# A change to a kernel

A Trainium2 kernel in raw Bass. Each change is traced through the code before it is run; then its result is given, and at the end why.

## The inputs

From the reference program:

~~~python
kernel_name = 'mk_gnn_resnorm_d4_gnn_r16_f038f3'
~~~

The reference program's inputs, by name, type and shape:

~~~text
x: float32 [6250, 32]
src: int32 [200000]
dst: int32 [200000]
edge_attr_32: float32 [200000, 32]
edge_weight: float32 [200000]
L1_gnn_lin0_w: float32 [32, 32]
L1_gnn_lin0_b: float32 [32]
L1_gnn_en1_w: float32 [128, 32]
L1_gnn_en1_b: float32 [128]
L1_gnn_en2_w: float32 [1024, 128]
L1_gnn_en2_b: float32 [1024]
L1_gnn_conv_bias: float32 [32]
L1_gnn_gru_wih: float32 [96, 32]
L1_gnn_gru_whh: float32 [96, 32]
L1_gnn_gru_bih: float32 [96]
L1_gnn_gru_bhh: float32 [96]
L2_gnn_weight: float32 [32, 32]
L2_gnn_bias: float32 [32]
~~~

## The kernel

This version passes the check below. Parts that the changes do not touch are left out, as marked.

~~~python
from contextlib import ExitStack, contextmanager
import concourse.bass as bass
from concourse import mybir
from concourse.alu_op_type import AluOpType as ALU
F32 = mybir.dt.float32
BF16 = mybir.dt.bfloat16
F16 = mybir.dt.float16
I32 = mybir.dt.int32
U32 = mybir.dt.uint32
ACT = mybir.ActivationFunctionType
AX = mybir.AxisListType.X
P = 128
NODES, D, EDGES, K = 6250, 32, 200000, 128
EQ, ET = 125, 1600
NQ, NM = 98, 64
WN = 8
NC = NM // WN
NB, PW = 4, 16
HI, LO = 49, 16
NW = HI * LO
# ... lines 21 to 28 stand in the diff
GATE = 4 * D
META = 5
ROW = META + D
STEPS0, STEPS1, ALPHA, EPS = 3, 6, 0.9, 1e-5
ST, SBODIES = 16, 50
HT, HBODIES = 40, 20
RT = ET // 16
# ... lines 36 to 39 left out
def phase(nc, *names):
    with ExitStack() as ctx:
        sems = [ctx.enter_context(nc.semaphore(n)) for n in names]
        with nc.Block() as block:
            yield (block, *sems)
        nc.gpsimd.dma_reset()
        for s in sems:
            nc.gpsimd.sem_clear(s)
        nc.all_engine_barrier()
class Chain:
    def __init__(self, eng, sem, base=0):
        self.eng, self.sem, self.base, self.n = eng, sem, base, 0
    def __call__(self, ins):
# ... lines 53 to 64 stand in the diff
def hold(eng, sem):
    eng.sem_inc(sem, 1)
class Mem:
    pass
def load_nodes(sp, dst, dram, sem):
    sp.dma_start(dst[0:FULL, :], dram[0:FULL * NM, :].rearrange("(q m) f -> q (m f)", m=NM)).then_inc(sem, 16)
    sp.dma_start(dst[FULL:FULL + 1, 0:REST * D],
                 dram[FULL * NM:NODES, :].rearrange("(q m) f -> q (m f)", q=1)).then_inc(sem, 16)
# ... lines 73 to 75 left out
        def _(sp):
            sp.dma_start(m.src[:, :], src.rearrange("(q t) -> q t", t=ET)).then_inc(edges_in, 16)
            sp.dma_start(m.dst[:, :], dst.rearrange("(q t) -> q t", t=ET)).then_inc(edges_in, 16)
            sp.dma_start(m.wcol[:, :], weight.rearrange("(q t) -> q t", t=ET)).then_inc(edges_in, 16)
            sp.wait_ge(edges_in, 48)
        @block.gpsimd
        def _(pool):
            nc.gpsimd.iota(m.iota_i[:, :], [[1, NW]], base=0, channel_multiplier=0).then_inc(iotas, 1)
            nc.gpsimd.iota(m.pcol_i[:, :], [[1, 1]], base=0, channel_multiplier=1).then_inc(iotas, 1)
# ... lines 85 to 119 left out
def count_windows(nc, m):
    with phase(nc, "hots", "counted", "stored", "filled", "turned", "copied") as (
# ... lines 122 to 136 left out
        def _(pe):
            for k in range(8):
# ... lines 139 to 141 left out
                for j in range(4):
                    c = (k % 4) * 4 + j
                    mm = nc.tensor.transpose(m.ps_g[0:RT, k % 4, j * EQ:(j + 1) * EQ], digit[:, c * RT:(c + 1) * RT],
                                             m.ident[0:EQ, 0:EQ])
                mm.then_inc(turned, 1)
            for g in range(2):
                half = slice(g * P, (g + 1) * P)
                mm = nc.tensor.matmul(m.ps_count[:, half], m.zero_b[0:1, 0:HI], m.zero_b[0:1, 0:P],
                                      start=True, stop=False, skip_group_check=True)
            mm.then_inc(counted, 2)
            with pe.Fori(0, HBODIES) as i:
                for h in range(2):
                    pe.wait_ge(hots, i * 4 + h * 2 + 2)
                    for t in range(HT):
                        g = (h * HT + t) % ST
                        mm = nc.tensor.matmul(m.ps_count[:, g * LO:(g + 1) * LO], m.hot_hi[h][:, t, :],
                                              m.hot_lo[h][:, t, :], start=False, stop=False, skip_group_check=True)
                    mm.then_inc(counted, 1)
            for g in range(2):
                half = slice(g * P, (g + 1) * P)
                mm = nc.tensor.matmul(m.ps_count[:, half], m.zero_b[0:1, 0:HI], m.zero_b[0:1, 0:P],
# ... lines 163 to 165 left out
        def _(act):
            for k in range(8):
                act.wait_ge(turned, k + 1)
                nc.scalar.activation(m.rows_t[:, k, :], m.ps_g[0:RT, k % 4, 0:4 * EQ], ACT.Copy).then_inc(copied, 1)
# ... lines 170 to 184 left out
def place_windows(nc, m):
    with phase(nc, "placed", "scanned", "split_up", "numbered", "kept") as (
            block, placed, scanned, split_up, numbered, kept):
        @block.vector
        def _(dve):
# ... lines 190 to 200 left out
            dve.sem_inc(scanned, 1)
# ... lines 202 to 208 left out
            do(V.tensor_scalar_add(m.first[:, :], m.first[:, :], float(PAD)))
            for c in range(OC):
                do(V.tensor_scalar_add(m.tnum[:, :], m.pcol[:, :], float(OQ * c)))
                do(V.tensor_scalar(b[0:OQ, :], m.first[0:OQ, :], m.tnum[0:OQ, 0:1], None, ALU.is_le))
                do(V.tensor_reduce(m.begun[:, :], b[0:OQ, :], AX, ALU.add))
                do(V.tensor_tensor(m.row_of[:, c:c + 1], m.tnum[0:OQ, :], m.begun[:, :], ALU.subtract))
# ... lines 215 to 220 stand in the diff
                do(V.tensor_tensor(m.starts[:, g * LO:(g + 1) * LO], m.starts[:, (g - 1) * LO:g * LO],
                                   m.count[:, (g - 1) * LO:g * LO], ALU.add))
        @block.sync
        def _(sp):
            sp.wait_ge(scanned, 1)
            sp.dma_start(m.row_dram.unsqueeze(0), m.first_slot[0:1, :]).then_inc(split_up, 16)
# ... lines 227 to 237 stand in the diff
               "scat_a", "scat_b", "win_a", "win_b", "own", "win_ready", "held_sp", "held_pool") as (
            block, row_meta, hots, compared, based, added, taken, started, used, attr_a, attr_b, scat_a, scat_b,
            win_a, win_b, own, win_ready, held_sp, held_pool):
        attr_in, scattered, win_in = (attr_a, attr_b), (scat_a, scat_b), (win_a, win_b)
        @block.sync
        def _(sp):
            for i in peeled(sp, SBODIES):
                for h in range(2):
                    half = i * 2 + h
                    sp.wait_ge(compared, half * ST + ST)
                    hold(sp, held_sp)
                    sp.wait_ge(hots, half * 5 + 5)
                    hold(sp, held_sp)
                    part = bass.ds(half * ST * EQ, ST * EQ)
                    sp.dma_start(m.win_row[h], m.win_rows[part].unsqueeze(0).broadcast_to([EQ, ST * EQ])).then_inc(
                        win_in[h], 16)
                    sp.dma_start(m.whi_row[h], m.whi_rows[part].unsqueeze(0).broadcast_to([HI, ST * EQ])).then_inc(
# ... lines 255 to 257 left out
                    sp.dma_start(m.rows[h][:, :, META:ROW],
                                 attr_v[:, bass.ds(i * 2 * ST + h * ST, ST), :]).then_inc(attr_in[h], 16)
# ... lines 260 to 273 left out
        def _(dve):
# ... lines 275 to 297 left out
            def place(i, half, h):
# ... lines 299 to 329 left out
        def _(pe):
            mm = nc.tensor.matmul
# ... lines 332 to 335 left out
            with pe.Fori(0, SBODIES) as i:
                for h in range(2):
                    half = i * 2 + h
# ... lines 339 to 358 left out
        def _(act):
            with act.Fori(0, SBODIES) as i:
                for h in range(2):
                    act.wait_ge(added, i * 2 + h + 1)
                    nc.scalar.activation(m.start_sb[h], m.ps_start, ACT.Copy).then_inc(started, 1)
def unpack_rows(nc, m):
    slots_v = m.slots.rearrange("(s t) r -> s (t r)", t=TP)
    with phase(nc, "rows_a", "rows_b", "rows_c", "rows_d", "meta_kept", "masked", "degs", "deg_sb",
               "deg_out_a", "deg_out_b", "deg_out_c", "deg_out_d", "held_sp") as (block, *sems):
        rows_in, (meta_kept, masked, degs, deg_sb), deg_out, held_sp = sems[0:4], sems[4:8], sems[8:12], sems[12]
        @block.sync
        def _(sp):
            with sp.Fori(0, BODIES) as i:
                for h in range(L):
                    n = i * L + h
                    sp.wait_ge(meta_kept, n * 2 + 2)
                    hold(sp, held_sp)
                    sp.wait_ge(degs, n + 1)
                    hold(sp, held_sp)
                    sp.dma_start(m.rowin[h], slots_v[:, bass.ds(n * TC * ROW, TC * ROW)]).then_inc(rows_in[h], 16)
        @block.vector
        def _(dve):
            V = nc.vector
            dve.sem_inc(meta_kept, 2 * L)
            with dve.Fori(0, BODIES) as i:
                for h in range(L):
                    n = i * L + h
                    dve.wait_ge(rows_in[h], i * 16 + 16)
                    rows = m.rowin[h].rearrange("s (t r) -> s t r", r=ROW)
# ... lines 388 to 392 left out
                    V.tensor_tensor(m.mask[h], rows[:, :, 1].unsqueeze(2).broadcast_to([P, TC, WN]),
                                    m.node1[:, :].unsqueeze(1).broadcast_to([P, TC, WN]),
                                    ALU.is_equal).then_inc(masked, 1)
        @block.tensor
        def _(pe):
            pe.sem_inc(degs, L)
            with pe.Fori(0, BODIES) as i:
                for h in range(L):
                    n = i * L + h
                    rows = m.rowin[h].rearrange("s (t r) -> s t r", r=ROW)
                    pe.wait_ge(rows_in[h], i * 16 + 16)
                    pe.wait_ge(masked, n + 1)
# ... lines 405 to 410 left out
        def _(act):
            act.sem_inc(deg_sb, 2)
            for i in peeled(act, BODIES):
                for h in range(L):
# ... lines 415 to 417 left out
                    nc.scalar.activation(m.deg_s[h], m.ps_deg[h % 2], ACT.Copy).then_inc(deg_sb, 1)
                    act.wait_ge(deg_sb, n + 3)
                    act.dma_start(m.deg_dram[:, bass.ds(n * TC * WN, TC * WN)], m.deg_s[h]).then_inc(deg_out[h], 16)
# ... lines 421 to 428 stand in the diff
        @block.vector
        def _(dve):
            V = nc.vector
# ... lines 432 to 437 stand in the diff
                V.tensor_scalar(m.into[ch % 2], m.rows_f[0:OQ, :], m.row_of[:, ch:ch + 1], None,
                                ALU.is_equal).then_inc(placed, 1)
            dve.wait_ge(summed, OC)
            for b in range(4):
                V.tensor_copy(m.src_c[:, b * (JT // 4):(b + 1) * (JT // 4)],
                              m.ps_g[:, b, 0:JT // 4]).then_inc(moved, 1)
            dve.wait_ge(moved, 4)
        @block.tensor
        def _(pe):
            def turn_chunk(ch):
                if ch >= 2:
# ... lines 449 to 454 stand in the diff
                    turn_chunk(ch + 1)
                pe.wait_ge(turned_sb, ch + 1)
                pe.wait_ge(placed, ch + 1)
                for b in range(4):
                    mm = nc.tensor.matmul(m.ps_g[:, b, 0:JT // 4], m.src_turned[ch % 2],
                                          m.into[ch % 2][:, b * (JT // 4):(b + 1) * (JT // 4)],
                                          start=(ch == 0), stop=(ch == OC - 1))
                mm.then_inc(summed, 1)
        @block.scalar
        def _(act):
            for ch in range(OC):
                act.wait_ge(turned, ch + 1)
                if ch >= 2:
                    act.wait_ge(summed, ch - 1)
                nc.scalar.activation(m.src_turned[ch % 2], m.ps_s2[ch % 2][0:OQ, 0:P], ACT.Copy).then_inc(turned_sb, 1)
def owner_of(own, c):
    return own.rearrange("t (q c) -> t c q", c=NC)[:, c, :]
def own_tiles(nc, m, dve, own, named, used):
    for ch in range(OC):
        if ch >= 2:
            dve.wait_ge(used, ch - 1)
        nc.vector.tensor_scalar(own[ch % 2], m.iota[0:OQ, :], m.win_of[:, ch:ch + 1], None, ALU.is_equal).then_inc(named, 1)
def node_degrees(nc, m):
    with phase(nc, "deg_in", "named", "summed", "copied", "rooted", "own") as (
            block, deg_in, named, summed, copied, rooted, own):
        @block.sync
        def _(sp):
            for j in range(3):
                sp.dma_start(m.deg_t[:, :, j * WN:(j + 1) * WN],
                             m.deg_dram[j, :].rearrange("(ch t n) -> t ch n", t=OQ, n=WN)).then_inc(deg_in, 16)
        @block.tensor
        def _(pe):
            pe.wait_ge(deg_in, 48)
            for ch in range(OC):
                pe.wait_ge(named, ch + 1)
                for c in range(NC):
                    mm = nc.tensor.matmul(m.ps_degree[:, c * 3 * WN:(c + 1) * 3 * WN], owner_of(m.own_e[ch % 2], c),
                                          m.deg_t[:, ch, :], start=(ch == 0 and c == 0), stop=(ch == OC - 1),
                                          skip_group_check=True)
                mm.then_inc(summed, 1)
        @block.vector
        def _(dve):
# ... lines 497 to 499 left out
            dve.wait_ge(summed, OC)
# ... lines 501 to 508 left out
            dve.sem_inc(copied, 1)
# ... lines 510 to 514 left out
        def _(act):
            act.wait_ge(copied, 1)
            nc.scalar.activation(m.deg_w, m.deg_w, ACT.Sqrt, scale=2.0 ** 30).then_inc(rooted, 1)
            for x in (m.inv_self, m.inv_in, m.inv_out):
                nc.scalar.activation(x, x, ACT.Sqrt).then_inc(rooted, 1)
def rows_of_batch(nc, m, i, h, q):
    first = h * TC + q * TS
    table = bass.at_runtime_partition(m.row_at[0:1, first:first + TS], i)
    _, rows = nc.values_load_multi_w_load_instructions(
# ... lines 524 to 541 stand in the diff
                            f(i, i * L + h - lag, h - lag)
                        elif not is_first(i):
                            f(i - 1, i * L + h - lag, h - lag + L)
            if tail is not None:
                tail()
            for late in range(max(lag for _, lag in steps)):
                for f, lag in steps:
                    if lag > late:
                        h = L + late - lag
# ... lines 551 to 623 stand in the diff
            pe.sem_inc(summed, L)
            pe.sem_inc(folded, L)
# ... lines 626 to 632 stand in the diff
                    s = mm(m.ps_s[:, a, :, :], m.xs[h][:, a * P:(a + 1) * P], m.mask[h][:, 4 * a:4 * a + 4, :],
                           start=True, stop=True)
                s.then_inc(summed, 1)
            def group(matmuls, pair):
                for x in matmuls:
                    d, j = x // 4, x % 4
                    last = mm(m.ps_pj[D * j:D * (j + 1), :], m.en2[:, x, :], m.g[pair][:, x, :, :],
                              start=(d == 0), stop=(d == D // 4 - 1))
                return last
            def outer(i, n, h):
                pe.wait_ge(eh_in[h % 2], i * 32 + h // 2 * 16 + 16)
                for u in range(U):
                    if u % (U // 2) == 0:
                        pe.wait_ge(made, 2 * n + u // (U // 2) + 1 + 2 * L)
                    pe.wait_ge(g_sb, n * U + u + 1)
# ... lines 648 to 651 left out
                    o.then_inc(g_done, 1)
                    if is_first(i) and h < 2:
                        continue
                    if u == U // 2 - 1:
                        if h % 2 == 0:
                            pe.wait_ge(g_sb, n * U + 4)
                            pe.wait_ge(pj_sb, n + 2)
                        first = (h % 2) * D // 2
                        last = group(range(first, first + D // 2), 1 - h // 2)
                        if h % 2 == 1:
                            last.then_inc(grouped, 2)
            def last_group():
                pe.wait_ge(g_sb, BODIES * L * U + 4)
                pe.wait_ge(pj_sb, BODIES * L + 2)
                group(range(D), 1).then_inc(grouped, 2)
            def fold(i, n, h):
                pe.wait_ge(s_sb, n * 4 + 5)
                pe.wait_ge(pj_sb, n - h % 2 + 6)
                pe.wait_ge(out_sb, n + 1)
                mm(m.ps_out, m.pj[h // 2][:, (h % 2) * P:(h % 2 + 1) * P], m.fold, start=True, stop=False)
                mm(m.ps_out, m.s[h], after, start=False, stop=True).then_inc(folded, 1)
            skewed(pe, (fold, 4), (sum_rows, 0), (outer, 0), tail=last_group)
        @block.scalar
        def _(act):
            copy = ACT.Copy
            act.sem_inc(s_sb, 1)
            act.sem_inc(out_sb, 1)
            act.sem_inc(g_sb, 4)
            act.sem_inc(pj_sb, 4)
            def copy_sums(i, n, h):
                act.wait_ge(summed, n + 1 + L)
                act.wait_ge(folded, n + 1)
                for j in range(4):
# ... lines 685 to 696 stand in the diff
                act.wait_ge(grouped, n + 5)
                act.wait_ge(folded, n - 3 + L)
                nc.scalar.activation(m.pj[h // 2], m.ps_pj, copy).then_inc(pj_sb, 2)
            def store(i, n, h):
                act.wait_ge(folded, n + 1 + L)
                wait_after_first(act, stored[h], i * 16)
# ... lines 703 to 709 stand in the diff
    GT, GJ = 16 * TC, 16 * JC
    per = 2 if weight is not None else 1
    with phase(nc, "idx_a", "idx_b", "idx_c", "idx_d", "got_a", "got_b", "got_c", "got_d", "put_a", "put_b", "put_c",
               "put_d", "in_a", "in_b", "in_c", "in_d", "st_a", "st_b", "st_c", "st_d", "masked", "summed", "s_sb",
               "folded", "out_sb", "landed", "held_sp", "held_pool", "attr_a", "attr_b", "eh_a", "eh_b", "unpacked", "turned",
               "turned_sb", "encoded", "biased", "relu") as (block, *sems):
        idx_in, got, put, loaded, stored = (sems[4 * k:4 * k + 4] for k in range(5))
        masked, summed, s_sb, folded, out_sb, landed, held_sp, held_pool = sems[20:28]
        attr_in, eh_out, (unpacked, turned, turned_sb, encoded, biased, relu) = sems[28:30], sems[30:32], sems[32:38]
        slots_v = m.slots.rearrange("(s t) r -> s (t r)", t=TP)
        def skewed(eng, *steps, bodies=BODIES):
# ... lines 721 to 733 left out
        def _(pool):
            for i in peeled(pool, JBODIES):
                for h in range(L):
                    pool.wait_ge(idx_in[h], i * 16 + 16)
                    wait_after_first(pool, put[h], i * 16)
# ... lines 739 to 746 left out
        def _(act):
            def prefetch(i, n, h):
                wait_after_first(act, got[h], i * GJ)
                act.dma_start(m.idx[h], m.src_c[:, bass.ds(n * JC, JC)]).then_inc(idx_in[h], 16)
            def keep(i, n, h):
                act.wait_ge(got[h], i * GJ + GJ)
                act.dma_start(m.xg_dram[:, bass.ds(n * JC * D, JC * D)], m.xg[h]).then_inc(put[h], 16)
                act.wait_ge(put[h], i * 16 + 16)
                act.sem_inc(landed, 1)
            skewed(act, (prefetch, 0), (keep, 2), bodies=JBODIES)
        @block.sync
        def _(sp):
            def fetch(i, n, h):
                for q in range(2):
                    rows = rows_of_batch(nc, m, i, h, q)
# ... lines 762 to 769 left out
            def store(i, n, h):
# ... lines 771 to 792 left out
        def _(dve):
# ... lines 794 to 796 left out
            def meta(n, word):
                return m.meta_t[:, bass.ds(n * TC * 3, TC * 3)].rearrange("s (t r) -> s t r", r=3)[:, :, word]
# ... lines 799 to 806 left out
            def copy_sums(i, n, h):
                dve.wait_ge(summed, n + 1 + L)
                dve.wait_ge(folded, n + 1)
                for j in range(4):
                    rows = slice(D * j, D * (j + 1))
# ... lines 812 to 846 left out
        def _(pe):
            mm = nc.tensor.matmul
# ... lines 849 to 880 left out
def add_tiles(nc, m):
    with phase(nc, "parts_a", "parts_b", "parts_c", "parts_d", "named", "agg") as (block, *sems):
# ... lines 883 to 885 left out
        def _(sp):
            parts = m.part_dram.rearrange("(ch t n) o -> t ch (n o)", t=OQ, n=WN)
            for j in range(4):
                a, b = bounds[j], bounds[j + 1]
                sp.dma_start(m.parts[:, a:b, :], parts[:, a:b, :]).then_inc(parts_in[j], 16)
        @block.vector
        def _(dve):
            own_tiles(nc, m, dve, m.own_p, named, agg)
        @block.tensor
        def _(pe):
            for ch in range(OC):
                if ch in bounds:
                    pe.wait_ge(parts_in[bounds.index(ch)], 16)
                pe.wait_ge(named, ch + 1)
                for c in range(NC):
                    mm = nc.tensor.matmul(m.agg_of[c], owner_of(m.own_p[ch % 2], c), m.parts[:, ch, :],
                                          start=(ch == 0 and c % 2 == 0), stop=(ch == OC - 1),
                                          skip_group_check=True)
                mm.then_inc(agg, 1)
            pe.wait_ge(agg, OC)
def by_node(x, rows=NM):
    return x.unsqueeze(2).broadcast_to([NQ, rows, D])
def by_feature(x, rows=NM):
# ... lines 909 to 912 left out
    V = nc.vector
# ... lines 914 to 934 left out
        def _(dve):
            do = Chain(dve, cleared)
            for t in (m.x, m.en1, m.lin0, m.gru_i, m.gru_h):
                do(nc.vector.memset(t, 0.0))
# ... lines 939 to 946 left out
            def spread(x, rows, times):
                return x.unsqueeze(0).unsqueeze(0).broadcast_to([rows, times, x.shape[0]])
# ... lines 949 to 969 left out
        def _(dve):
            do = Chain(dve, own)
            V = nc.vector
            do(V.tensor_tensor(m.gate_b[:, 0:2 * D], m.bias_i[:, 0:2 * D], m.bias_h[:, 0:2 * D], ALU.add))
            do(V.tensor_copy(m.gate_b[:, 2 * D:3 * D], m.bias_i[:, 2 * D:3 * D]))
            do(V.tensor_copy(m.gate_b[:, 3 * D:GATE], m.bias_h[:, 2 * D:3 * D]))
# ... lines 976 to 979 left out
            def _(dve):
                do = Chain(dve, own)
                do(nc.vector.tensor_tensor(feats(m.y), feats(src), by_node(m.inv_w), ALU.mult))
                dve.sem_inc(ready, 1)
            @block.sync
            def _(sp):
                store_nodes(sp, m, m.y, ready, stored)
# ... lines 987 to 1004 left out
            def _(sp):
                store_nodes(sp, m, m.y, ready, stored)
# ... lines 1007 to 1015 left out
        def _(dve):
            layer_norm(nc, m, Chain(dve, own), to_act, from_act, m.x, m.h)
        @block.scalar
        def _(act):
            root_for_norm(nc, m, act, to_act, from_act)
def turn(nc, m, pe, x, out_i, turned, turned_sb):
    for c in range(NB):
# ... lines 1023 to 1025 left out
        for j in range(4):
            mm = nc.tensor.transpose(m.ps_s2[s % 2][:, j * NQ:(j + 1) * NQ], x[:, (4 * c + j) * P:(4 * c + j + 1) * P],
# ... lines 1028 to 1035 left out
def first_state(nc, m):
    with phase(nc, "turned", "turned_sb", "out_ps", "biased", "ready", "stored") as (
            block, turned, turned_sb, out_ps, biased, ready, stored):
        @block.tensor
        def _(pe):
            turn(nc, m, pe, m.x, 0, turned, turned_sb)
            pe.wait_ge(turned_sb, NB)
            for c in range(NB):
                for j in range(4):
                    mm = nc.tensor.matmul(m.agg[c][:, j * P:(j + 1) * P], m.turned_m[:, 4 * c + j, :], m.lin0,
                                          start=True, stop=True)
            mm.then_inc(out_ps, 1)
        @block.scalar
        def _(act):
            copy_turned(nc, m, act, m.turned_m, 0, turned, turned_sb)
            act.wait_ge(biased, NB)
            nc.scalar.activation(m.h, m.h, ACT.Relu).then_inc(ready, 1)
        @block.vector
        def _(dve):
            dve.wait_ge(out_ps, 1)
            for c in range(NB):
                nc.vector.tensor_tensor(feats(m.h[:, c * PW * D:(c + 1) * PW * D]), feats(m.agg[c]),
                                        by_feature(m.lin0_b, PW), ALU.add).then_inc(biased, 1)
        @block.sync
        def _(sp):
            store_nodes(sp, m, m.h, ready, stored)
# ... lines 1062 to 1112 left out
        def _(sp):
            store_nodes(sp, m, m.h, ready, stored)
# ... lines 1115 to 1124 left out
        def _(dve):
            Chain(dve, own)(nc.vector.tensor_tensor(feats(m.y), feats(m.x), by_node(by), ALU.mult))
            dve.sem_inc(ready, 1)
        @block.sync
        def _(sp):
            store_nodes(sp, m, m.y, ready, stored)
# ... lines 1131 to 1136 left out
        def _(dve):
            V = nc.vector
            do = Chain(dve, own)
            for c in range(NB):
                do(V.tensor_tensor(feats(m.h[:, c * PW * D:(c + 1) * PW * D]), feats(m.agg[c]),
                                   by_node(m.inv_in[:, c * PW:(c + 1) * PW], PW), ALU.mult))
            do(V.tensor_tensor(feats(m.h), feats(m.h), by_feature(m.b2), ALU.add))
            do(V.tensor_scalar_max(m.h, m.h, 0.0))
# ... lines 1145 to 1151 left out
        def _(dve):
            V = nc.vector
            do = Chain(dve, own)
            for c in range(NB):
                part = slice(c * PW * D, (c + 1) * PW * D)
                do(V.tensor_tensor(m.h[:, part], m.agg[c], m.y[:, part], ALU.add))
            do(V.tensor_tensor(feats(m.h), feats(m.h), by_node(m.inv_self), ALU.mult))
    norm_phase(nc, m)
def store_result(nc, m, out):
    with phase(nc, "stored") as (block, stored):
        @block.sync
        def _(sp):
            sp.dma_start(out[0:FULL * NM, :].rearrange("(q m) f -> q (m f)", m=NM),
                         m.x[0:FULL, :]).then_inc(stored, 16)
            sp.dma_start(out[FULL * NM:NODES, :].rearrange("(q m) f -> q (m f)", q=1),
                         m.x[FULL:FULL + 1, 0:REST * D]).then_inc(stored, 16)
            sp.wait_ge(stored, 32)
def build(nc, x, src, dst, attr, weight, w, out):
    m = Mem()
    with ExitStack() as whole:
        def make(stack):
            def sb(name, shape, dt=F32, halves=0):
                if halves:
                    return [stack.enter_context(nc.sbuf_tensor(f"sb_{name}{i}", shape, dt))[:] for i in range(halves)]
                return stack.enter_context(nc.sbuf_tensor(f"sb_{name}", shape, dt))[:]
            return sb
        sb = make(whole)
        dram = lambda name, shape, dt=F32: nc.dram_tensor(name, shape, dt, kind="Internal").ap()
        m.slots = dram("slots", [P * TP, ROW])
        m.eh_dram = dram("eh", [P, TP * K])
        m.node_dram = dram("node_rows", [NQ * NM, D])
        m.part_dram = dram("parts", [TP * WN, D])
# ... lines 1184 to 1190 stand in the diff
        m.ps_g = banks4
        m.agg = [banks4[0:NQ, c, :] for c in range(NB)]
        m.agg_of = [banks4[0:NQ, c // 2, (c % 2) * WN * D:(c % 2 + 1) * WN * D] for c in range(NC)]
        m.ps_pair = [banks4[:, b, :].rearrange("k (t i n) -> k t i n", t=2, n=WN) for b in range(4)]
        m.ps_s = banks_s[:, 0, 0:TC * WN].rearrange("p (a j n) -> p a j n", j=4, n=WN)
# ... lines 1196 to 1198 left out
        m.mask_ps = [banks_p[:, 1, h * TC * WN:(h + 1) * TC * WN].rearrange("p (t n) -> p t n", n=WN) for h in range(L)]
        m.ps_p2 = [banks_p[0:NQ, h, :] for h in range(2)]
        m.ps_count = banks_s[0:HI, 0, 0:ST * LO]
        m.ps_src = banks_s[0:NQ, 1, 0:NM]
        m.ps_base = [banks4[0:EQ, b, 0:ST * LO] for b in range(2)]
        m.ps_start = banks4[0:HI, 2, 0:ST * LO]
# ... lines 1205 to 1213 stand in the diff
        m.deg_w, m.positive, m.inv_w, m.inv_self, m.inv_in, m.inv_out, m.stat = (
            sb(n, [NQ, NM]) for n in ("deg_w", "positive", "inv_w", "inv_self", "inv_in", "inv_out", "stat"))
        with ExitStack() as setup:
            sb = make(setup)
            m.win, m.whi, m.wlo, m.shi, m.slo = (sb(n, [EQ, ET]) for n in ("win", "whi", "wlo", "shi", "slo"))
            m.meta = sb("meta", [EQ, ET * META])
            m.pcol = sb("pcol", [P, 1])
            m.before = sb("before", [P, P])
            m.zero_b = sb("zero_b", [1, P], BF16)
            m.count, m.starts, m.total = sb("count", [HI, ST * LO]), sb("starts", [HI, ST * LO]), sb("total", [HI, LO])
            m.zeros = sb("zeros", [P, OQ * ROW])
            with ExitStack() as stage:
                sb = make(stage)
                m.src, m.dst, m.tmp_i, m.key_i = (sb(n, [EQ, ET], I32) for n in ("src", "dst", "tmp_i", "key_i"))
                m.wcol = sb("wcol", [EQ, ET])
                m.iota_i, m.pcol_i = sb("iota_i", [P, NW], I32), sb("pcol_i", [P, 1], I32)
                prepare_edges(nc, m, src, dst, weight)
            with ExitStack() as stage:
                sb = make(stage)
# ... lines 1233 to 1239 stand in the diff
                count_windows(nc, m)
                place_windows(nc, m)
            with ExitStack() as stage:
                sb = make(stage)
                m.start_sb = sb("start_sb", [HI, ST * LO], halves=2)
# ... lines 1245 to 1248 left out
                m.ahead, m.win_now = sb("ahead", [EQ, ST], halves=2), sb("win_now", [EQ, ST], halves=2)
# ... lines 1250 to 1252 left out
                m.rows = sb("rows", [EQ, ST, ROW], halves=2)
# ... lines 1254 to 1259 left out
        sb = make(whole)
        m.src_c, m.meta_t = sb("src_c", [P, JT], U32), sb("meta_t", [P, TP * 3])
        m.mask = sb("mask", [P, TC, WN], halves=L)
        eh = sb("eh_sb", [P, 2, TC * K])
        m.eh = [eh[:, h] for h in range(2)]
# ... lines 1265 to 1269 left out
        m.gru_i, m.gru_h = sb("gru_i", [P, 4 * GATE]), sb("gru_h", [P, 4 * GATE])
        m.bias_i, m.bias_h, m.gate_b = (sb(n, [NQ, k]) for n, k in (("bias_i", 96), ("bias_h", 96), ("gate_b", GATE)))
        load_everything(nc, m, x, w)
        with ExitStack() as encode:
# ... lines 1274 to 1279 stand in the diff
            m.deg_t = sb("deg_t", [OQ, OC, 3 * WN])
            m.own_e = sb("own_e", [OQ, NW], halves=2)
            unpack_rows(nc, m)
            close_up_sources(nc, m)
# ... lines 1284 to 1291 stand in the diff
        m.parts = g[0:OQ, 0].rearrange("p i t n -> p (i t n)")[:, 0:OC * WN * D].rearrange("p (ch x) -> p ch x", ch=OC)
        m.gates = g[0:NQ, 1].rearrange("p i t n -> p (i t n)")
        m.s_diag = sb("s", [P, TC // 4, 4, WN], halves=L)
        m.s = [x.rearrange("p a j n -> p (a j n)") for x in m.s_diag]
        m.part = sb("part", [P, D], halves=L)
        m.pj = sb("pj", [P, 2 * P], halves=2)
        spread = spread.rearrange("p h t i n -> p (h t i n)")
# ... lines 1299 to 1305 left out
            def _(dve):
                do = Chain(dve, own)
                for x in m.s:
                    do(nc.vector.memset(x, 0.0))
# ... lines 1310 to 1314 left out
def kernel(x, src, dst, edge_attr_32, edge_weight, L1_gnn_lin0_w, L1_gnn_lin0_b, L1_gnn_en1_w, L1_gnn_en1_b,
# ... lines 1316 to 1322 left out
    def put(name, a):
        arrays[name] = np.ascontiguousarray(a)
        return nc.dram_tensor(name, arrays[name].shape, mybir.dt.from_np(arrays[name].dtype), kind="ExternalInput").ap()
# ... lines 1326 to 1339 left out
~~~

## The check

Each version is built for the chip and then run in the instruction-level simulator with its race detector on. The run must end, and the outputs must be finite and agree with the reference within bounds. A version can fail by a data race, a semaphore race, a deadlock, NaN or inf, wrong values, a read of memory that it has not written, or a refusal by the build. The simulator fills memory that was never written with NaN and refuses most reads of bytes that still belong to an earlier tile.

## Change 1, to the kernel above

~~~diff
--- before.py
+++ after.py
@@ -21,8 +21,10 @@
 TC, L, BODIES = 16, 4, 38
 TP = L * TC * BODIES
 TS = TC // 2
-JC, JBODIES, JL = 8, 49, 32
+JC, JBODIES = 8, 49
 JT = L * JC * JBODIES
+RING = 64
+AT = TS + 1
 EC, BATCHES = 8, L * BODIES
 OQ, OC = 128, 19
 PAD = TP - (EDGES - 1) // P - NW
@@ -53,12 +55,15 @@
         self.n += 1
         ins.then_inc(self.sem, 1)
         self.eng.wait_ge(self.sem, self.base + self.n)
-def peeled(eng, count, ahead=1):
+def peeled(eng, count, ahead=1, behind=0):
     yield from range(ahead)
-    with eng.Fori(ahead, count) as i:
+    with eng.Fori(ahead, count - behind) as i:
         yield i
+    yield from range(count - behind, count)
 def is_first(i):
     return isinstance(i, int) and i == 0
+def is_last(i, count):
+    return isinstance(i, int) and i == count - 1
 def wait_after_first(eng, sem, value):
     if not is_first(value):
         eng.wait_ge(sem, value)
@@ -215,6 +220,8 @@
                 do(V.tensor_scalar(m.win_of[:, c:c + 1], m.begun[:, :], -1.0, float(NW), ALU.mult, ALU.add))
             do(V.tensor_scalar(m.row_of[:, :], m.row_of[:, :], float(1 - PAD), 0.0, ALU.add, ALU.max))
             do(V.tensor_copy(m.row_of_i[:, :], m.row_of[:, :]))
+            do(V.tensor_scalar(m.ring_of_i[:, :], m.row_of_i[:, :], RING - 1, 5, ALU.bitwise_and, ALU.logical_shift_left))
+            do(V.tensor_scalar(m.block_of_i[:, :], m.row_of_i[:, :], 3, 0xff, ALU.logical_shift_right, ALU.bitwise_and))
             dve.sem_inc(numbered, 1)
             dve.wait_ge(split_up, 32)
             for g in range(1, ST):
@@ -227,11 +234,16 @@
             sp.wait_ge(split_up, 16)
             sp.dma_start(m.starts[:, 0:LO], m.row_dram.rearrange("(h l) -> h l", l=LO)).then_inc(split_up, 16)
             sp.wait_ge(numbered, 1)
-            sp.dma_start(m.row_of_dram.rearrange("(ch t) -> t ch", t=OQ), m.row_of_i[:, :],
+            for kept_in, numbers in ((m.row_of_dram, m.row_of_i), (m.ring_of_dram, m.ring_of_i), (m.block_of_dram, m.block_of_i)):
+                sp.dma_start(kept_in.rearrange("(ch t) -> t ch", t=OQ), numbers[:, :],
+                             allow_slow_non_contiguous=True).then_inc(kept, 16)
+            sp.wait_ge(kept, 48)
+            sp.dma_start(m.row_at[:, :], m.row_of_dram.rearrange("(i k) -> i k", k=L * TC)).then_inc(kept, 16)
+            halves = m.ring_at.rearrange("i (g a) -> i g a", a=AT)
+            sp.dma_start(halves[:, :, 0:TS], m.ring_of_dram.rearrange("(i g e) -> i g e", g=2 * L, e=TS)).then_inc(kept, 16)
+            sp.dma_start(halves[:, :, TS:AT], m.block_of_dram.rearrange("(i g e) -> i g e", g=2 * L, e=TS)[:, :, TS - 1:TS],
                          allow_slow_non_contiguous=True).then_inc(kept, 16)
-            sp.wait_ge(kept, 16)
-            sp.dma_start(m.row_at[:, :], m.row_of_dram.rearrange("(i k) -> i k", k=L * TC)).then_inc(kept, 16)
-            sp.wait_ge(kept, 32)
+            sp.wait_ge(kept, 96)
 def scatter_rows(nc, m, attr):
     attr_v = attr.rearrange("(q t) f -> q t f", t=ET)
     with phase(nc, "row_meta", "hots", "compared", "based", "added", "taken", "started", "used", "attr_a", "attr_b",
@@ -421,8 +433,16 @@
             for h in range(L):
                 act.wait_ge(deg_out[h], BODIES * 16)
 def close_up_sources(nc, m):
-    with phase(nc, "numbers", "counted", "turned", "turned_sb", "placed", "summed", "moved") as (
-            block, numbers, counted, turned, turned_sb, placed, summed, moved):
+    with phase(nc, "numbers", "counted", "turned", "turned_sb", "placed", "summed", "moved", "reached", "totalled",
+               "rounded", "kept") as (
+            block, numbers, counted, turned, turned_sb, placed, summed, moved, reached, totalled, rounded, kept):
+        @block.sync
+        def _(sp):
+            sp.wait_ge(rounded, 3)
+            sp.dma_start(m.need_dram.unsqueeze(0), m.need_i[:, :]).then_inc(kept, 16)
+            sp.wait_ge(kept, 16)
+            sp.dma_start(m.need_at[:, :], m.need_dram.rearrange("(i k) -> i k", k=L)).then_inc(kept, 16)
+            sp.wait_ge(kept, 32)
         @block.gpsimd
         def _(pool):
             nc.gpsimd.iota(m.rows_i[:, :], [[1, JT]], base=0, channel_multiplier=0).then_inc(numbers, 1)
@@ -432,6 +452,15 @@
             dve.wait_ge(numbers, 1)
             V.tensor_copy(m.rows_f[:, :], m.rows_i[:, :]).then_inc(counted, 1)
             dve.wait_ge(counted, 1)
+            ends = m.rows_f.rearrange("p (b e) -> p b e", e=JC)[0:OQ, :, JC - 1]
+            V.memset(m.ones[:, :], 1.0).then_inc(reached, 1)
+            for ch in range(OC):
+                V.tensor_scalar(m.reached[:, ch, :], ends, m.row_of[:, ch:ch + 1], None, ALU.is_ge).then_inc(reached, 1)
+            dve.wait_ge(totalled, 1)
+            do = Chain(dve, rounded)
+            do(V.tensor_scalar_add(m.need_f[:, :], m.ps_need, float(TS - 1)))
+            do(V.tensor_copy(m.need_i[:, :], m.need_f[:, :]))
+            do(V.tensor_scalar(m.need_i[:, :], m.need_i[:, :], 3, 0xffff, ALU.logical_shift_right, ALU.bitwise_and))
             for ch in range(OC):
                 if ch >= 2:
                     dve.wait_ge(summed, ch - 1)
@@ -449,6 +478,10 @@
                     pe.wait_ge(turned_sb, ch - 1)
                 nc.tensor.transpose(m.ps_s2[ch % 2][0:OQ, 0:P], m.src_t[:, ch * OQ:(ch + 1) * OQ],
                                     m.ident[:, :]).then_inc(turned, 1)
+            pe.wait_ge(reached, OC + 1)
+            for ch in range(OC):
+                mm = nc.tensor.matmul(m.ps_need, m.ones[:, :], m.reached[:, ch, :], start=(ch == 0), stop=(ch == OC - 1))
+            mm.then_inc(totalled, 1)
             turn_chunk(0)
             for ch in range(OC):
                 if ch + 1 < OC:
@@ -524,18 +557,46 @@
         table, engines=[mybir.EngineType.SP], min_val=0, max_val=JT - 1,
         skip_runtime_bounds_check_because="place_windows keeps every number between 0 and JT - 1")
     return rows
+def ring_rows(nc, m, engine, i, h, q):
+    first = (2 * h + q) * AT
+    table = bass.at_runtime_partition(m.ring_at[0:1, first:first + AT], i)
+    _, places = nc.values_load_multi_w_load_instructions(
+        table, engines=[engine], min_val=0, max_val=(RING - 1) * D,
+        skip_runtime_bounds_check_because="place_windows keeps every place within the ring and every block below JT // JC")
+    return places
+def gather_rows(nc, m, pool, got, room, held):
+    for b in range(JT // JC):
+        if b >= RING // JC:
+            pool.wait_ge(room, b - RING // JC + 1)
+            hold(pool, held)
+        for t in range(JC):
+            row = b * JC + t
+            nc.gpsimd.indirect_dma_start(
+                m.xg_ring[:, row % RING * D:(row % RING + 1) * D], None, m.node_dram,
+                bass.IndirectOffsetOnAxis(ap=m.src_c[:, row:row + 1], axis=0)).then_inc(got[b % L], 16)
+def count_blocks(nc, m, sp, got, landed, copied, room):
+    for i in peeled(sp, JBODIES):
+        if not is_first(i):
+            table = bass.at_runtime_partition(m.need_at[0:1, 0:L], i - 1)
+            _, need = nc.values_load_multi_w_load_instructions(
+                table, engines=[mybir.EngineType.SP], min_val=1, max_val=2 * L * BODIES,
+                skip_runtime_bounds_check_because="close_up_sources counts at least the tile of row 0, and no more than all")
+        for j in range(L):
+            sp.wait_ge(got[j], i * 16 * JC + 16 * JC)
+            sp.sem_inc(landed, 1)
+            if not is_first(i):
+                sp.wait_ge(copied, need[j])
+                sp.sem_inc(room, 1)
 def conv_pass(nc, m, after):
-    GT, U = 16 * TC, TC // 2
-    sizes = [JL] * 47 + [16, 16, 16, 8, 8]
-    starts = [sum(sizes[:b]) for b in range(len(sizes))]
-    lane = lambda counts, b: 16 * sum(counts[b % 2:b + 1:2])
-    with phase(nc, "got_a", "got_b", "put_a", "put_b", "in_a", "in_b", "in_c", "in_d", "eh_a", "eh_b",
-               "st_a", "st_b", "st_c", "st_d", "landed", "masked", "twinned", "made", "summed", "g_done", "g_sb",
-               "s_sb", "grouped", "pj_sb", "folded", "out_sb", "held_sp") as (block, *sems):
-        got, put, loaded, eh_in, stored = sems[0:2], sems[2:4], sems[4:8], sems[8:10], sems[10:14]
-        (landed, masked, twinned, made, summed, g_done, g_sb, s_sb, grouped, pj_sb, folded, out_sb, held_sp) = sems[14:27]
-        def skewed(eng, *steps, tail=None):
-            for i in peeled(eng, BODIES, ahead=2):
+    U = TC // 2
+    with phase(nc, "got_a", "got_b", "got_c", "got_d", "eh_a", "eh_b", "st_a", "st_b", "st_c", "st_d", "landed", "room",
+               "copied", "masked", "twinned", "made", "summed", "g_done", "g_sb", "s_sb", "grouped", "pj_sb", "folded",
+               "out_sb", "held_dve", "held_pool") as (block, *sems):
+        got, eh_in, stored = sems[0:4], sems[4:6], sems[6:10]
+        (landed, room, copied, masked, twinned, made, summed, g_done, g_sb, s_sb, grouped, pj_sb, folded, out_sb,
+         held_dve, held_pool) = sems[10:26]
+        def skewed(eng, *steps, tail=None, behind=0):
+            for i in peeled(eng, BODIES, ahead=2, behind=behind):
                 for h in range(L):
                     for f, lag in steps:
                         if h >= lag:
@@ -551,73 +612,46 @@
                         f(BODIES - 1, (BODIES - 1) * L + h, h)
         @block.gpsimd
         def _(pool):
-            def keep(b):
-                pool.wait_ge(got[b % 2], lane(sizes, b))
-                row = starts[b]
-                pool.dma_start(m.xg_dram[:, row * D:(row + sizes[b]) * D], m.xg_two[b % 2][:, 0:sizes[b] * D]).then_inc(
-                    put[b % 2], 16)
-            def count(b):
-                pool.wait_ge(put[b % 2], b // 2 * 16 + 16)
-                pool.sem_inc(landed, sizes[b] // 8)
-            for b in range(len(sizes)):
-                for t in range(sizes[b]):
-                    row = starts[b] + t
-                    nc.gpsimd.indirect_dma_start(
-                        m.xg_two[b % 2][:, t * D:(t + 1) * D], None, m.node_dram,
-                        bass.IndirectOffsetOnAxis(ap=m.src_c[:, row:row + 1], axis=0)).then_inc(got[b % 2], 16)
-                    if b > 0 and t == 2:
-                        keep(b - 1)
-                    if b > 0 and t == 6:
-                        count(b - 1)
-            keep(len(sizes) - 1)
-            count(len(sizes) - 1)
-        @block.sync
-        def _(sp):
-            def fetch(i, n, h):
-                for q in range(2):
-                    rows = rows_of_batch(nc, m, i, h, q)
-                    if q == 0:
-                        sp.wait_ge(summed, n + 1)
-                        sp.wait_ge(made, 2 * n + 2)
-                        hold(sp, held_sp)
-                    sp.wait_ge(landed, ((rows[TS - 1] >> 3) & 255) + 1)
-                    hold(sp, held_sp)
-                    for t in range(TS):
-                        sp.dma_start(m.xs[h][:, (q * TS + t) * D:(q * TS + t + 1) * D],
-                                     m.xg_dram[:, bass.ds(rows[t] * D, D)]).then_inc(loaded[h], 16)
-            def fetch_eh(i, n, h):
-                sp.wait_ge(g_done, (n - 1 + L) * U)
-                hold(sp, held_sp)
-                sp.dma_start(m.eh[h % 2], m.eh_dram[:, bass.ds(n * TC * K, TC * K)]).then_inc(eh_in[h % 2], 16)
-            skewed(sp, (fetch, 0), (fetch_eh, 1))
+            gather_rows(nc, m, pool, got, room, held_pool)
+        @block.sync
+        def _(sp):
+            count_blocks(nc, m, sp, got, landed, copied, room)
         @block.vector
         def _(dve):
             V = nc.vector
             dve.sem_inc(made, 2 * L)
             def meta(n, word):
                 return m.meta_t[:, bass.ds(n * TC * 3, TC * 3)].rearrange("s (t r) -> s t r", r=3)[:, :, word]
-            with dve.Fori(0, BODIES) as i:
-                for h in range(L):
-                    n = i * L + h
-                    dve.wait_ge(summed, n + 1)
-                    dve.wait_ge(made, 2 * n + 2)
-                    V.tensor_tensor(m.mask[h], meta(n, 0).unsqueeze(2).broadcast_to([P, TC, WN]),
-                                    m.node1[:, :].unsqueeze(1).broadcast_to([P, TC, WN]),
-                                    ALU.is_equal).then_inc(masked, 1)
-                    V.tensor_tensor(m.mask_ps[h], meta(n, 0).unsqueeze(2).broadcast_to([P, TC, WN]),
-                                    m.node1[:, :].unsqueeze(1).broadcast_to([P, TC, WN]),
-                                    ALU.is_equal).then_inc(twinned, 1)
+            def prepare(i, n, h):
+                dve.wait_ge(summed, n + 1)
+                dve.wait_ge(made, 2 * n + 2)
+                V.tensor_tensor(m.mask[h], meta(n, 0).unsqueeze(2).broadcast_to([P, TC, WN]),
+                                m.node1[:, :].unsqueeze(1).broadcast_to([P, TC, WN]),
+                                ALU.is_equal).then_inc(masked, 1)
+                V.tensor_tensor(m.mask_ps[h], meta(n, 0).unsqueeze(2).broadcast_to([P, TC, WN]),
+                                m.node1[:, :].unsqueeze(1).broadcast_to([P, TC, WN]),
+                                ALU.is_equal).then_inc(twinned, 1)
+                for q in range(2):
+                    places = ring_rows(nc, m, mybir.EngineType.DVE, i, h, q)
+                    dve.wait_ge(landed, places[TS] + 1)
+                    hold(dve, held_dve)
+                    for t in range(TS):
+                        c = V.tensor_copy(m.xs[h][:, (q * TS + t) * D:(q * TS + t + 1) * D], m.xg_ring[:, bass.ds(places[t], D)])
+                    c.then_inc(copied, 1)
+            def spread_half(q):
+                def spread(i, n, h):
+                    tiles = slice(q * TS, (q + 1) * TS)
                     dve.wait_ge(twinned, n + 1)
-                    dve.wait_ge(loaded[h], i * GT + GT)
-                    for q in range(2):
-                        tiles = slice(q * TS, (q + 1) * TS)
-                        dve.wait_ge(g_done, (n - 1 + L) * U + (q + 1) * U // 2)
-                        V.tensor_tensor(
-                            m.spread[q],
-                            m.xs[h].rearrange("s (t i) -> s t i", i=D)[:, tiles, :].unsqueeze(3)
-                            .broadcast_to([P, TS, D, WN]),
-                            m.mask_ps[h][:, tiles, :].unsqueeze(2).broadcast_to([P, TS, D, WN]),
-                            ALU.mult).then_inc(made, 1)
+                    dve.wait_ge(copied, 2 * n + q + 1)
+                    dve.wait_ge(g_done, (n - 1 + L) * U + (q + 1) * U // 2)
+                    V.tensor_tensor(
+                        m.spread[q],
+                        m.xs[h].rearrange("s (t i) -> s t i", i=D)[:, tiles, :].unsqueeze(3)
+                        .broadcast_to([P, TS, D, WN]),
+                        m.mask_ps[h][:, tiles, :].unsqueeze(2).broadcast_to([P, TS, D, WN]),
+                        ALU.mult).then_inc(made, 1)
+                return spread
+            skewed(dve, (spread_half(0), 1), (prepare, 0), (spread_half(1), 1))
         @block.tensor
         def _(pe):
             mm = nc.tensor.matmul
@@ -626,7 +660,7 @@
             pe.sem_inc(grouped, 4)
             pe.sem_inc(g_done, L * U)
             def sum_rows(i, n, h):
-                pe.wait_ge(loaded[h], i * GT + GT)
+                pe.wait_ge(copied, 2 * n + 2)
                 pe.wait_ge(masked, n + 1)
                 pe.wait_ge(s_sb, n * 4 + 1)
                 for a in range(TC // 4):
@@ -685,12 +719,17 @@
                     rows = slice(D * j, D * (j + 1))
                     nc.scalar.activation(m.s_diag[h][rows, :, j, :],
                                          m.ps_s[rows, :, j, :], copy).then_inc(s_sb, 1)
+            def fetch_eh(n, h):
+                act.dma_start(m.eh[h % 2], m.eh_dram[:, bass.ds(n * TC * K, TC * K)]).then_inc(eh_in[h % 2], 16)
             def copy_outer(i, n, h):
                 for u in range(U):
                     act.wait_ge(g_done, (n + L) * U + u + 1)
                     t = (h % 2) * TC + 2 * u
                     nc.scalar.activation(m.g[h // 2][:, :, t:t + 2, :],
                                          m.ps_pair[u % 4].rearrange("k t i n -> k i t n"), copy).then_inc(g_sb, 1)
+                if not (is_last(i, BODIES) and h >= L - 2):
+                    act.wait_ge(g_done, (n + L) * U + U)
+                    fetch_eh(n + 2, h)
             def copy_groups(i, n, h):
                 if h % 2 == 0:
                     return
@@ -703,7 +742,9 @@
                 nc.scalar.activation(m.part[h], m.ps_out, copy).then_inc(out_sb, 1)
                 act.wait_ge(out_sb, n + 2)
                 act.dma_start(m.part_dram[bass.ds(n * TC * WN, TC * WN), :], m.part[h]).then_inc(stored[h], 16)
-            skewed(act, (store, 4), (copy_sums, 0), (copy_outer, 0), (copy_groups, 2))
+            for h in range(2):
+                fetch_eh(h, h)
+            skewed(act, (store, 4), (copy_sums, 0), (copy_outer, 0), (copy_groups, 2), behind=1)
             for h in range(L):
                 act.wait_ge(stored[h], BODIES * 16)
 def plain_pass(nc, m, weight, after, encode=None):
@@ -1184,7 +1225,9 @@
         m.deg_dram = dram("degree_parts", [3, TP * WN])
         m.row_dram = dram("window_counts", [NW])
         m.win_rows, m.whi_rows = dram("window_rows", [ET * EQ], F16), dram("window_digits", [ET * EQ], F16)
-        m.row_of_dram = dram("row_numbers", [TP], I32)
+        m.row_of_dram, m.ring_of_dram, m.block_of_dram = (
+            dram(n, [TP], I32) for n in ("row_numbers", "ring_places", "row_blocks"))
+        m.need_dram = dram("tiles_needed", [JT // JC], I32)
         m.xg_dram = dram("gathered_rows", [P, JT * D])
         psum = lambda name, n: whole.enter_context(nc.psum_tensor(name, [P, n, 512], F32))[:]
         banks4, banks_s, banks_p = psum("banks4", 4), psum("banks_s", 2), psum("banks_p", 2)
@@ -1205,9 +1248,11 @@
         m.ps_turn = banks_p[:, 0, 0:EC * D]
         m.ps_deg = [banks4[0:3, b, 0:TC * WN] for b in range(2)]
         m.ps_eh = [banks4[:, 2 * b:2 * b + 2, :] for b in range(2)]
+        m.ps_need = banks_p[0:1, 0, 0:JT // JC]
         m.ps_degree = banks4[0:NQ, 1, 0:NC * 3 * WN]
         m.iota, m.win_of = sb("iota", [P, NW]), sb("win_of", [OQ, OC])
         m.row_of, m.row_at = sb("row_of", [OQ, OC]), sb("row_at", [BODIES, L * TC], I32)
+        m.ring_at, m.need_at = sb("ring_at", [BODIES, 2 * L * AT], I32), sb("need_at", [JBODIES, L], I32)
         m.ident = sb("ident", [P, P])
         m.node1, m.fold = sb("node1", [P, WN]), sb("fold", [P, D])
         m.deg_out = sb("deg_out", [NQ, NM])
@@ -1233,7 +1278,8 @@
                 m.cnt, m.tiles, m.scan0, m.scan1, m.first, m.first_slot = (
                     sb(n, [P, NW]) for n in ("cnt", "tiles", "scan0", "scan1", "first", "first_slot"))
                 m.cnt_i = sb("cnt_i", [P, NW], I32)
-                m.tnum, m.begun, m.row_of_i = sb("tnum", [P, 1]), sb("begun", [OQ, 1]), sb("row_of_i", [OQ, OC], I32)
+                m.tnum, m.begun = sb("tnum", [P, 1]), sb("begun", [OQ, 1])
+                m.row_of_i, m.ring_of_i, m.block_of_i = (sb(n, [OQ, OC], I32) for n in ("row_of_i", "ring_of_i", "block_of_i"))
                 m.hot_hi = sb("hot_hi", [EQ, HT, HI], BF16, halves=2)
                 m.hot_lo = sb("hot_lo", [EQ, HT, LO], BF16, halves=2)
                 m.rows_t = sb("rows_t", [RT, 8, 4 * EQ], F16)
@@ -1274,6 +1320,8 @@
             sb = make(encode)
             m.src_t = sb("src_t", [P, TP])
             m.rows_i, m.rows_f = sb("rows_i", [P, JT], I32), sb("rows_f", [P, JT])
+            m.ones, m.reached = sb("ones", [OQ, 1]), sb("reached", [OQ, OC, JT // JC])
+            m.need_f, m.need_i = sb("need_f", [1, JT // JC]), sb("need_i", [1, JT // JC], I32)
             m.into, m.src_turned = sb("into", [OQ, JT], halves=2), sb("src_turned", [OQ, P], halves=2)
             m.rowin = sb("rowin", [P, TC * ROW], halves=L)
             m.deg_s = sb("deg_s", [3, TC * WN], halves=L)
@@ -1284,8 +1332,9 @@
             node_degrees(nc, m)
         sb = make(whole)
         m.idx = sb("idx", [P, JC], U32, halves=L)
-        xg = sb("xg", [P, 2 * JL * D])
-        m.xg, m.xg_two = ([xg[:, h * n:(h + 1) * n] for h in range(k)] for k, n in ((L, JC * D), (2, JL * D)))
+        xg = sb("xg", [P, RING * D])
+        m.xg_ring = xg
+        m.xg = [xg[:, h * JC * D:(h + 1) * JC * D] for h in range(L)]
         m.xs = sb("xs", [P, TC * D], halves=L)
         spread, g = sb("spread", [P, 2, TS, D, WN]), sb("g", [P, 2, D, 2 * TC, WN])
         m.spread, m.g = [spread[:, h] for h in range(2)], [g[:, h] for h in range(2)]
~~~

### Trace

1. Hunks in order.
- Constants: JL goes; RING = 64 and AT = TS + 1 = 9 arrive.
- `peeled` gains `behind`; `is_last` is new.
- place_windows: ring_of_i and block_of_i from row_of_i; sync stores three arrays, then loads row_at and ring_at, `kept` up to 96.
- close_up_sources: ones, reached, ps_need, need_f, need_i, need_dram, need_at; semaphores reached, totalled, rounded, kept.
- New ring_rows, gather_rows, count_blocks.
- conv_pass: xg_dram round trip and `loaded`, `put` removed; got[0..3], room, copied added; DVE copies ring to xs; fetch_eh moves to the scalar queue.
- Allocations: xg becomes [P, RING * D].

2. Ring tables. TP = 2432 = 128 * 19 = 38 * 64, and 38 * 8 * 8 = 2432, so both rearranges fit. `RING - 1, 5, ALU.bitwise_and, ALU.logical_shift_left` gives at most 63 * 32 = 2016, the declared max. Rows reach 2431 - 784 + 1 - 86 = 1562, block 195, below 0xff. Operands are int32 in SBUF. Each result is chained by `do`, then `dve.sem_inc(numbered, 1)` releases the DMAs.

3. Their DMAs. Three stores share `kept`; could the loads begin early? `sp.wait_ge(kept, 48)` asks for all increments of all three, so no partial sum meets it. The three loads end at 96 and write disjoint columns 0:8 and 8:9 of each group. Closed by those totals.

4. need. `ends` picks rows 8b + 7, 196 values. The DVE increments reached 1 + 19 = 20 times; PE waits `OC + 1` = 20. Matmul: ones [128,1] with reached [128,196] gives [1,196] in ps_need, 784 bytes, within one bank. PE posts totalled before any turn_chunk, and the DVE waits for it before its `into` tiles, so no cycle. The ps_s2 definition is left out; its bank is not decided here. Chain counts rounded to 3, which the sync engine awaits. (2432 + 7) >> 3 = 304 = 2 * L * BODIES, the declared max; the least is at least 1 since the padding tiles have row 0.

5. Space. xg was 2 * 32 * 32 * 4 = 8192 bytes, now 64 * 32 * 4 = 8192. reached adds 19 * 196 * 4 = 14896 bytes in the encode stack; its total cannot be formed because allocations are left out.

6. Ring deadlock? A half-tile ending in block B waits landed B + 1. To gather B, Pool needs `room >= B - 7`, so block B - 8 released. That comes after landed step B - 4 and `copied >= need[B-8]`. Eight consecutive tiles advance by at most seven rows if row numbers rise by 0 or 1. Thus the half-tile touches nothing before block B - 1, and half-tiles counted by need[B-8], and by need[B-5] which SP passes before landed B + 1, come earlier. At the end b = 195 needs room 188, while SP supplies 48 * 4 = 192. No cycle.

7. Overwrite of the ring. Block 8 rewrites block 0's columns. Room 1 follows copied need[0], and copied is posted by the eighth copy, `c.then_inc(copied, 1)`. The Trainium skill's TensorE page describes the Vector queue as strict FIFO, so the last copy's completion covers the seven before it. The removed `loaded` waits are replaced by `pe.wait_ge(copied, 2 * n + 2)` and the spread's `2 * n + q + 1`.

8. xs reuse. `prepare` waits summed n + 1 (seeded 4) and made 2n + 2 (seeded 8), so tile n - 4 has been summed and spread before xs[h] is written. The spreads of n - 1 use another h. Ordered.

9. eh. fetch_eh(0), fetch_eh(1) start eh_in[0] and eh_in[1]. After g_done of n, scalar issues n + 2 into eh[h % 2]. PE's `outer` for n had already waited eh_in, and only then posted g_done, so at most one transfer per eh_in is outstanding. With behind=1, body 37 is an integer and h = 2, 3 skip; totals are 76 transfers per semaphore. Sound.

10. The gather semaphores. Does each wait on `got[j]` identify its own block? Pool posts `.then_inc(got[b % L], 16)`, eight DMAs and 128 per block. SP first trip: `sp.wait_ge(got[j], i * 16 * JC + 16 * JC)`, so got[0] >= 128 for block 0. Pool's only guard is `if b >= RING // JC`, that is b >= 8. Blocks 0 to 7 are therefore issued with no wait at all. Block 0 and block 4 both count on got[0], blocks 1 and 5 on got[1], and so on.

11. Can the mixture reach 128? Each DMA delivers its 16 as separate +1 writes from engines that finish independently. The Trainium skill's DMA page warns that two DMAs in flight on one semaphore can let a wait pass before the earlier one has landed, because the later one's early completions fill the count. For example, block 0 may hold 127 increments with one engine's last share outstanding; block 4's first completion on another engine makes 128. SP then posts landed = 1, and the DVE may copy block 0's columns while a gather is still writing them. The same Pool queue does not close this: that page states that nothing orders DMAs across the 16 engines.

12. Middle trip. Block 8 also uses got[0], but needs room 1, which SP posts at i = 1, j = 0 after got[0] >= 256. For b >= 8, block b comes after the wait for block b - 4, so one block per lane is outstanding. Last trip, b = 195: room 188 follows the wait for block 191. The fault is confined to blocks 4 to 7 beside 0 to 3, on every call of conv_pass. The removed code avoided it: `keep(b - 1)` waited its lane in full before block b + 1 began using it.

13. Remaining: ring_rows loads nine values on the DVE from ring_at, written in an earlier phase; dynamic `bass.ds` reads on the DVE already exist through meta_t. Whether the builder has registers enough is not printed.

14. Forecast: the ring's reuse and its counts hold, but the first waits on got can be met by increments of blocks 4 to 7, so a detector of ambiguous waits should object at the start of conv_pass. The possible stale read in the ring follows from that ambiguity and ranks after it. A semaphore race is the expected first failure.

Verdict before the run: it fails with a semaphore race (chance of passing: 19 in 100).

### Result

The version failed with a semaphore race.

~~~text
SemaphoreRace: Pool (I-12463) increments semaphore 160:got_a from 128 to 144 and is not ordered after SP (I-17448)'s wait for it >= 128, which can be met by Pool (I-12367) (incremented it to 16), Pool (I-12370) (incremented it to 32), Pool (I-12373) (incremented it to 48), Pool (I-12376) (incremented it to 64), Pool (I-12379) (incremented it to 80), Pool (I-12382) (incremented it to 96), Pool (I-12385) (incremented it to 112), Pool (I-12388) (incremented it to 128) and also by Pool (I-12370) (incremented it to 32), Pool (I-12373) (incremented it to 48), Pool (I-12376) (incremented it to 64), Pool (I-12379) (incremented it to 80), Pool (I-12382) (incremented it to 96), Pool (I-12385) (incremented it to 112), Pool (I-12388) (incremented it to 128) and this update: on hardware the wait may pass after either.
~~~

## Why change 1 failed

Another version passed the same check. Against the failing version (the hunks that bear on the fault; 3 others are left out):

~~~diff
--- before.py
+++ after.py
@@ -564,10 +564,13 @@
         table, engines=[engine], min_val=0, max_val=(RING - 1) * D,
         skip_runtime_bounds_check_because="place_windows keeps every place within the ring and every block below JT // JC")
     return places
-def gather_rows(nc, m, pool, got, room, held):
+def gather_rows(nc, m, pool, got, landed, room, held):
     for b in range(JT // JC):
         if b >= RING // JC:
             pool.wait_ge(room, b - RING // JC + 1)
+            hold(pool, held)
+        elif b >= L:
+            pool.wait_ge(landed, b - L + 1)
             hold(pool, held)
         for t in range(JC):
             row = b * JC + t
@@ -612,7 +615,7 @@
                         f(BODIES - 1, (BODIES - 1) * L + h, h)
         @block.gpsimd
         def _(pool):
-            gather_rows(nc, m, pool, got, room, held_pool)
+            gather_rows(nc, m, pool, got, landed, room, held_pool)
         @block.sync
         def _(sp):
             count_blocks(nc, m, sp, got, landed, copied, room)
~~~

`gather_rows` gives block b's eight gathers `.then_inc(got[b % L], 16)`, but its only guard is `if b >= RING // JC`. Pool therefore issues blocks 0 to 7 without waiting, and blocks 0 and 4 both count on got_a.

SP's first `sp.wait_ge(got[j], i * 16 * JC + 16 * JC)` asks for 128, meant to be block 0. In the message I-12367 to I-12388, three apart, are those eight gathers. I-12463 is 96 ids after the first, which is likely block 4's first gather (32 gathers later). The wait can be met by all eight, or without I-12367 but with I-12463. The rule, where all the increments are DMAs' as here, is that an increment which a wait did not count must be ordered after that wait or after the increments that the wait counted; block 4's first gather is ordered after neither.

The added `elif b >= L:` with `pool.wait_ge(landed, b - L + 1)` makes block 4 wait for landed 1, which SP posts only after got_a reached 128; blocks 5 to 7 follow likewise. Passing `landed` at the call serves this. From block 8 on, `room` already implies the same order, so this is a cure.

A chip could be harmed: the DMA page says later engine completions can fill an earlier DMA's count, measured as stale reads on trn2. Here the DVE could copy ring columns still being written (not run).

The trace in hindsight. The forecast was right. Step 10 decided it, with the lane arithmetic in step 11; step 12 correctly confined the overlap to blocks 4 to 7 beside 0 to 3, since room b - 7 is posted at SP's step b - 4. The possible stale ring read in step 11 goes away in the passing version with the same guard. The printed hunks keep the ring, but three other hunks are not shown, so the pass does not by itself settle the doubts in steps 4, 5 and 13, where allocations, ps_s2 or registers are not printed. Step 6 rests on row numbers rising by 0 or 1, and step 7 infers completion order from a FIFO queue; a simulator pass settles neither for the chip.

To carry over. When a ring gives its slots fewer semaphores than it has blocks, check that the first blocks, issued before the reuse guard begins, still wait for the earlier DMAs on the same semaphore to be counted.
